# A change to a kernel

A Trainium2 kernel in raw Bass. Each change is traced through the code before it is run; then its result is given, and at the end why.

## The inputs

From the reference program:

~~~python
kernel_name = 'mk_macaron_d1_jaxref_r8_7475c8'
~~~

The reference program's inputs, by name, type and shape:

~~~text
L0_attn_x: float32 [2, 512, 256]
L0_attn_Wq: float32 [256, 128]
L0_attn_Wk: float32 [256, 128]
L0_attn_Wkg1: float32 [256, 16]
L0_attn_Wkg2: float32 [16, 128]
L0_attn_bkg2: float32 [128]
L0_attn_Wv: float32 [256, 256]
L0_attn_Wg: float32 [256, 256]
L0_attn_bg: float32 [256]
L0_attn_Wo: float32 [256, 256]
L0_attn_ln1_w: float32 [256]
L0_attn_ln2_w: float32 [256]
L0_attn_W1: float32 [256, 704]
L0_attn_W3: float32 [256, 704]
L0_attn_W2: float32 [704, 256]
L0_ffn_weight: float32 [256, 256]
L0_ffn_bias: float32 [256]
~~~

## The kernel

This version passes the check below. Parts that the changes do not touch are left out, as marked.

~~~python
from collections import Counter
from contextlib import ExitStack
import numpy as np
import concourse.bass as bass
from concourse import mybir
F32 = mybir.dt.float32
BF16 = mybir.dt.bfloat16
F16 = mybir.dt.float16
ALU = mybir.AluOpType
ACT = mybir.ActivationFunctionType
AX = mybir.AxisListType
P = 128
B, L, D = 2, 512, 256
KC = D // P
H = 16
KD = D // 2 // H
HD = D // H
RANK = 16
HID = 704
FULL = HID // P
LAST = HID - FULL * P
OCT = P // H
QMAX = 127.0
OFFSET = 1536.0
ROUND = 12582912.0 + 0x6600
EPS = 1e-5
NORMALIZER = 16.0
KSCALE = float(D // H) ** -0.5
TABLES = {"exp": "natural_log_exp_and_others", "silu": "silu_and_others"}
TILES = B * L // P
UNITS = [(0, 0, 1), (0, 1, 1), (0, 2, 2), (1, 0, 2), (1, 2, 1), (1, 3, 1)]
NU = len(UNITS)
WIDEST = P * max(count for _, _, count in UNITS)
def whole(block):
    return block.bitcast(F16).rearrange("p (n two) -> p n two", two=2)[:, :, 0]
def batch(u):
    return UNITS[u][0]
def count(u):
    return UNITS[u][2]
def width(u):
    return P * UNITS[u][2]
def first_tile(u):
    b, first, _ = UNITS[u]
    return b * (L // P) + first
def tiles_of(u):
    return first_tile(u), first_tile(u) + count(u)
def tiles(u):
    return slice(*tiles_of(u))
def tokens(u):
    return slice(P * first_tile(u), P * first_tile(u) + width(u))
def own(u):
    _, first, _ = UNITS[u]
    return slice(P * first, P * first + width(u))
ORDER = (0, 2, 4, 6, 1, 3, 5, 7)
GROUP = 4
NG = HD // GROUP
JOINED = [512 // width(u) for u in range(NU)]
SCANS = [HD // n for n in JOINED]
CONTINUED = [u for u in range(NU) if UNITS[u][1]]
SHARED = {5: 0}
BIG = 4000.0
PAIRS = 3
def stages(text):
    return [tuple(int(w) if w.isdigit() else w for w in stage.split()) for stage in text.split(",")]
STAGES = {
    "sync": stages(
        "x 0, x 1, x 2, wload kg, x 3, wload wv, x 4, wload wkq, x 5, wload wgo, wload w13, wload w2, load 0 0, "
        "load 0 2, load 0 4, load 0 6, load 0 1, load 0 3, load 0 5, load 0 7, load 1 0, load 1 2, load 1 4, load "
        "1 6, load 1 1, load 1 3, load 1 5, load 1 7, load 2 0, load 2 2, load 2 4, load 2 6, load 2 1, load 2 3, "
        "load 2 5, load 2 7, load 3 0, load 3 2, load 3 4, load 3 6, load 3 1, load 3 3, load 3 5, load 3 7, load "
        "4 0, load 4 2, load 4 4, load 4 6, load 4 1, load 4 3, load 4 5, load 4 7, load 5 0, load 5 2, load 5 4, "
        "load 5 6, load 5 1, load 5 3, load 5 5, load 5 7, store 0, store 1, store 2, store 3, store 4, store 5"),
    "gpsimd": stages(
        "bias, xb 0, xb 1, xb 2, xb 3, xs 1 0, nbz, wvc, xs 1 1, xs 1 2, nm 0, xb 4, xs 1 3, xs 1 4, nm 1, decay "
        "0, xb 5, kv 0 0, kv 0 2, kv 0 4, kv 0 6, xs 1 5, kv 0 1, nrs 3, kv 0 3, kv 0 5, nm 2, nm 3, decay 1, kv "
        "0 7, nrs 4, kv 1 0, kv 1 2, kv 1 4, kv 1 6, kv 1 1, kv 1 3, kv 1 5, kv 1 7, nm 4, decay 2, kv 2 0, kv 2 "
        "2, kv 2 4, kv 2 6, mrs 0, nrs 5, kv 2 1, kv 2 3, nm 5, skip 0, kv 2 5, kv 2 7, kv 3 0, kv 3 2, decay 3, "
        "kv 3 4, mrs 1, kv 3 6, kv 3 1, kv 3 3, kv 3 5, kv 3 7, kv 4 0, mrs 2, kv 4 2, kv 4 4, kv 4 6, kv 4 1, kv "
        "4 3, kv 4 5, kv 4 7, decay 4, kv 5 0, kv 5 2, kv 5 4, skip 1, skip 2, kv 5 6, kv 5 1, decay 5, kv 5 3, "
        "kv 5 5, kv 5 7, x2b 0, mrs 3, mrs 4, x2b 1, x2b 2, skip 3, mrs 5, skip 4, skip 5, xs 2 0, xs 2 1, xs 2 "
        "2, x2b 3, x2b 4, xs 2 3, x2b 5, xs 2 4, xs 2 5"),
    "vector": stages(
        "consts, stats 1 0, stats 1 1, wmax, wround, wqT, amax 1 0, amax 1 1, stats 1 2, stats 1 3, vsum, ffn 1 "
        "0, stats 1 4, moments 0, amax 1 2, norm1 0, amax 1 3, ffn 1 1, stats 1 5, moments 1, ffn 1 2, amax 1 4, "
        "norm1 1, moments 2, ffn 1 3, norm1 2, amax 1 5, ffn 1 4, moments 3, scan 0 0, moments 4, scan 0 1, qs 0 "
        "0, qs 0 1, scan 0 2, scan 0 3, qs 0 2, qs 0 3, ffn 1 5, carry 1 0, og 0, scan 1 0, scan 1 1, on 0, qs 1 "
        "0, qs 1 1, carry 1 1, res 0, scan 1 2, scan 1 3, qs 1 2, qs 1 3, moments 5, carry 2 0, og 1, scan 2 0, "
        "scan 2 1, on 1, scan 2 2, scan 2 3, res 1, qs 2 0, qs 2 1, carry 2 1, hid 0 0, scan 2 4, hid 0 1, scan 2 "
        "5, hid 0 2, scan 2 6, scan 2 7, qs 2 2, qs 2 3, x2 0, scan 3 0, scan 3 1, stats 2 0, og 2, on 2, qs 3 0, "
        "hid 1 0, scan 3 2, res 2, scan 3 3, hid 1 1, scan 3 4, scan 3 5, scan 3 6, qs 3 1, hid 1 2, scan 3 7, qs "
        "3 2, qs 3 3, carry 4 0, scan 4 0, x2 1, hid 2 0, carry 4 1, scan 4 1, og 3, qs 4 0, scan 4 2, hid 2 1, "
        "on 3, hid 2 2, scan 4 3, res 3, carry 5 0, carry 5 1, qs 4 1, qs 4 2, qs 4 3, stats 2 1, scan 5 0, scan "
        "5 1, og 4, x2 2, amax 2 0, on 4, stats 2 2, qs 5 0, qs 5 1, scan 5 2, res 4, hid 3 0, scan 5 3, hid 3 1, "
        "qs 5 2, qs 5 3, hid 3 2, amax 2 1, amax 2 2, og 5, on 5, x2 3, res 5, hid 4 0, hid 4 1, hid 4 2, stats 2 "
        "3, x2 4, hid 5 0, hid 5 1, stats 2 4, ffn 2 0, hid 5 2, amax 2 3, amax 2 4, ffn 2 1, x2 5, stats 2 5, "
        "ffn 2 2, amax 2 5, ffn 2 3, ffn 2 4, ffn 2 5"),
    "scalar": stages(
        "cen 1 0, cen 1 1, wround, wdiag, round 1 0, round 1 1, wqT, hws, xqT 1 0, xqT 1 1, cen 1 2, cen 1 3, cen "
        "1 4, gw, nrs 0, round 1 2, xnT 1 0, xqT 1 2, v 0, round 1 3, nrs 1, z 0, xqT 1 3, round 1 4, k 0, xnT 1 "
        "1, cen 1 5, xqT 1 4, nrs 2, k 1, z 1, v 1, a 0, xnT 1 2, table silu, g 0, g 1, g 2, round 1 5, xin 0, "
        "norm1 3, v 2, xqT 1 5, xnT 1 3, table exp, a 1, osq 0, z 2, xin 1, rstd 0, k 2, norm1 4, xin 2, xnT 1 4, "
        "k 3, z 3, sq 0, v 3, a 2, v 4, osq 1, k 4, norm2 0, z 4, rstd 1, table silu, g 3, norm1 5, xnT 2 0, g 4, "
        "silu 0 0, xnT 1 5, sq 1, xin 3, silu 0 1, silu 0 2, xin 4, table exp, a 3, v 5, k 5, norm2 1, z 5, osq "
        "2, xnT 2 1, rstd 2, table silu, silu 1 0, silu 1 1, sq 2, norm2 2, g 5, xnT 2 2, silu 1 2, silu 2 0, "
        "table exp, a 4, osq 3, table silu, silu 2 1, table exp, rstd 3, table silu, silu 2 2, table exp, a 5, "
        "cen 2 0, sq 3, norm2 3, osq 4, xin 5, xnT 2 3, cen 2 1, rstd 4, table silu, silu 3 0, sq 4, cen 2 2, "
        "norm2 4, silu 3 1, silu 3 2, osq 5, xnT 2 4, round 2 0, round 2 1, table exp, rstd 5, sq 5, table silu, "
        "silu 4 0, round 2 2, norm2 5, silu 4 1, silu 4 2, xnT 2 5, cen 2 3, xqT 2 0, xqT 2 1, silu 5 0, silu 5 "
        "1, silu 5 2, cen 2 4, round 2 3, xqT 2 2, round 2 4, cen 2 5, xqT 2 3, xqT 2 4, round 2 5, xqT 2 5"),
    "tensor": stages(
        "warm0 14, wquant, wscale, xqT 1 0, xqT 1 1, ffn 1 0, warm 5, gatew, warm 5, xnT 1 0, ffn 1 1, xqT 1 2, v "
        "0, ffn 1 2, kz 0, xqT 1 3, warm 8, xnT 1 1, ffn 1 3, q 0, xqT 1 4, kz 1, q 1, ffn 1 4, v 1, xnT 1 2, g "
        "0, g 1, g 2, v 2, xqT 1 5, xnT 1 3, kz 2, ffn 1 5, sum 0 0, sum 0 1, q 2, var 0, kz 3, wo 0, xnT 1 4, v "
        "3, sum 1 0, v 4, kz 4, sum 1 1, g 3, var 1, q 3, xnT 2 0, wo 1, g 4, xnT 1 5, up 0 0, up 0 1, up 0 2, v "
        "5, kz 5, down 0 0, down 0 1, down 0 2, sum 2 0, sum 2 1, q 4, xnT 2 1, var 2, up 1 0, wo 2, up 1 1, g 5, "
        "down 1 0, down 1 1, xnT 2 2, up 1 2, up 2 0, down 1 2, sum 3 0, sum 3 1, up 2 1, var 3, up 2 2, wo 3, q "
        "5, down 2 0, down 2 1, sum 4 0, sum 4 1, xnT 2 3, down 2 2, var 4, up 3 0, wo 4, up 3 1, up 3 2, sum 5 "
        "0, sum 5 1, xnT 2 4, down 3 0, var 5, down 3 1, down 3 2, wo 5, up 4 0, up 4 1, up 4 2, xnT 2 5, down 4 "
        "0, down 4 1, xqT 2 0, xqT 2 1, down 4 2, up 5 0, up 5 1, ffn 2 0, up 5 2, down 5 0, xqT 2 2, ffn 2 1, "
        "down 5 1, down 5 2, ffn 2 2, xqT 2 3, xqT 2 4, ffn 2 3, ffn 2 4, xqT 2 5, ffn 2 5"),
}
ROTATING = (4, 5, 6, 7)
DECAY_BANK, Q_BANK, O_BANK = 0, 1, 3
def keys_of(s):
    if s[0] in ("sum", "q", "warm", "warm0"):
        return []
    if s[0] == "wquant":
        return [("wqT", k) for k in range(KC)]
    if s[0] == "wscale":
        return [("ws",)]
    if s[0] == "up":
        return [("upa", *s[1:]), ("upb", *s[1:])]
    if s[0] == "down":
        return [("x2", s[1])]
    return [s]
def bank_plan():
# ... lines 137 to 140 left out
    for at, s in enumerate(STAGES["tensor"]):
        def idle():
            return min((number for number in ROTATING if number not in held), key=used.get)
        if s[0] == "warm":
            plan[("warm", at)] = (idle(), 0, last.get(idle()))
        for key in keys_of(s):
            n += 1
            if key not in plan:
# ... lines 149 to 151 left out
                last[number] = key
                held.add(number)
            left[key] -= 1
            used[plan[key][0]] = n
            if not left[key]:
                held.discard(plan[key][0])
    return plan
PLAN = bank_plan()
def macaron_block(nc, x, w_ffn, small, gate, w_v, w_kq, w_go, w_up, w_down, out):
    ctx = ExitStack()
    with ctx:
        def sb(name, shape, dt=F32):
            return ctx.enter_context(nc.sbuf_tensor(name, shape, dt))
        def sem(name):
            return ctx.enter_context(nc.semaphore(name))
        x_in = sb("x_in", [P, TILES, D])
        x1 = sb("x1", [P, TILES, D])
        xin = sb("xin", [P, TILES, D])
        cen = sb("cen", [P, TILES, D])
        xqT = sb("xqT", [P, KC, B * L], BF16)
        xT = sb("xT", [P, KC, B * L])
        k_sb = sb("k_sb", [P, B * L])
        v_sb = sb("v_sb", [P, 2 * B * L])
        lg = sb("lg", [P, 2, WIDEST])
        rl = sb("rl", [P, 2, WIDEST])
        gs = sb("gs", [P, 2 * B * L])
        gl = sb("gl", [P, 2, WIDEST])
        gl_first = sb("gl_first", [P, 2])
        first = sb("first", [P, 2])
        kv = sb("kv", [P, sum(HD * width(u) for u in range(NU) if u not in SHARED)])
        qs = sb("qs", [P, 2, OCT * WIDEST])
        osq = sb("osq", [P, 2, 2 * WIDEST])
        og = sb("og", [P, 2, 2 * WIDEST])
        sil = sb("sil", [P, 2, 2 * WIDEST])
        hid = sb("hid", [P, 2, FULL * WIDEST])
        hid_last = sb("hid_last", [P, 2, WIDEST])
        wv = sb("wv", [P, KC, D])
        wkq = sb("wkq", [P, 2, KC, P])
        wgo = sb("wgo", [P, 4, D])
        gw = sb("gw", [P, KC, P])
        wup = sb("wup", [P, KC, 2 * HID])
        w2 = sb("w2", [P, FULL + 1, D])
        vsum = sb("vsum", [P, KC * H])
        ident = sb("ident", [P, P])
        ident16 = sb("ident16", [P, P], F16)
        ones = sb("ones", [P, P])
        zeros = sb("zeros", [P, 512], BF16)
        headmean = sb("headmean", [P, P])
        pick = sb("pick", [P, 2, 32])
        w_in = sb("w_in", [P, 2, D])
        wqT = sb("wqT", [P, KC, D], BF16)
        wdiag = sb("wdiag", [P, 2, P])
        half_ws = sb("half_ws", [P, D])
        smalls = sb("smalls", [P, 7 + D])
# ... lines 206 to 210 left out
        half_exp = sb("half_exp", [P, 2, 2])
        stats = sb("stats", [P, TILES, 6])
        mv = sb("mv", [P, 3, TILES, 2])
        var = sb("var", [P, 2, TILES])
        amax = sb("amax", [P, 2, TILES])
        xs = sb("xs", [P, 2, TILES])
        inv = sb("inv", [P, 2, TILES])
        nvar = sb("nvar", [P, 2, TILES])
        nrs = sb("nrs", [P, 2, TILES])
        nm = sb("nm", [P, 2, TILES])
        ssum = sb("ssum", [P, TILES])
        mrs = sb("mrs", [P, TILES])
        bank = [ctx.enter_context(nc.psum_tensor(f"bank{i}", [P, 512], F32)) for i in range(8)]
        filled = {i: sem(f"filled{i}") for i in ROTATING}
# ... lines 225 to 233 left out
        scalar_step = sem("scalar_step")
        pool_step = sem("pool_step")
        matrices_ready = sem("matrices_ready")
        wscale_ready = sem("wscale_ready")
# ... lines 238 to 259 left out
        v_ready = sem("v_ready")
        v_spread = [[sem(f"v_spread{i}_{c}") for c in range(OCT)] for i in range(2)]
        k_ready = sem("k_ready")
        q_ready = sem("q_ready")
# ... lines 264 to 268 left out
        first_ready = sem("first_ready")
        xin_ready = sem("xin_ready")
        g_ready = sem("g_ready")
        kv_ready = sem("kv_ready")
        scanned = sem("scanned")
        carried = sem("carried")
# ... lines 275 to 318 left out
        def to_fill(key):
            number, _, former = PLAN[key]
            if former:
                nc.tensor.wait_ge(*emptied_by(former))
                if former[0] == "kz":
                    nc.tensor.wait_ge(rl_ready, former[1] + 1)
            return bank[number], filled[number]
        def complete(eng, key):
            number, fills, _ = PLAN[key]
            eng.wait_ge(filled[number], fills)
            return bank[number]
        def rows_of(a, u):
            b, first, count = UNITS[u]
            return a[b, first * P:(first + count) * P, :].rearrange("(i p) c -> p i c", p=P)
        def all_of(a, u):
            return a[:, tiles(u), :].rearrange("p i c -> p (i c)")
        def gated(u):
            return gs[:, 2 * tokens(u).start:2 * tokens(u).stop]
        def segments(u):
            base = sum(HD * width(v) for v in range(SHARED.get(u, u)))
            return kv[:, base:base + HD * width(u)].rearrange("p (s n) -> p s n", n=width(u))
        def values(u):
            return v_sb[:, 2 * tokens(u).start:2 * tokens(u).stop]
        def nth_pair(u, c):
            return OCT * u + ORDER.index(c) + 1
        def pair(c):
            at = 2 * ORDER.index(c)
            return slice(at, at + 2)
        def quads(g):
            return slice(GROUP * g, GROUP * g + GROUP)
        def products(u, par):
            return qs[:, par, 0:OCT * width(u)].rearrange("p (s n) -> p s n", n=width(u))
        def scans_before(u):
            return sum(SCANS[:u])
        def halves_before(u):
            return 2 * sum(v < u for v in CONTINUED)
# ... lines 355 to 361 left out
        def _(sync):
            for s in STAGES["sync"]:
# ... lines 364 to 380 left out
                elif s[0] == "load":
                    _, u, c = s
                    sync.wait_ge(v_ready, u + 1)
                    if u in SHARED and c == ORDER[0]:
                        former = SHARED[u]
                        sync.wait_ge(qs_ready, NG * (former + 1))
                        sync.wait_ge(carried, halves_before(former + 2))
                    if u >= 2:
                        sync.wait_ge(kv_ready, nth_pair(u - 2, c))
                    n = 2 * width(u)
                    src = values(u)[c::OCT, :]
# ... lines 392 to 399 left out
        def _(pool):
# ... lines 401 to 416 left out
            steps = 0
            def step():
                nonlocal steps
                steps += 1
                return steps
            for s in STAGES["gpsimd"]:
                if s[0] == "bias":
                    pool.wait_ge(small_loaded, 16)
                    pool.tensor_scalar(half_bias[:, :], half_bias[:, :], 0.5, 0.0, ALU.mult, ALU.add
                                       ).then_inc(const_step, 1)
                elif s[0] == "nbz":
                    pool.wait_ge(small_loaded, 16)
                    pool.tensor_scalar(nbz[:, :], bz[:, :], -1.0, 0.0, ALU.mult, ALU.add).then_inc(nbz_ready, 1)
                elif s[0] == "wvc":
                    pool.wait_ge(vsum_ready, 1)
                    for k in range(KC):
                        for t in range(2):
                            half = wv[:, k, t * P:t * P + P].rearrange("p (h c) -> p h c", h=H)
                            ins = pool.tensor_tensor(half, half, vsum[:, k * H:k * H + H].unsqueeze(2).broadcast_to([P, H, OCT]),
                                                     ALU.add)
                        ins.then_inc(wv_ready, 1)
                elif s[0] == "xb":
# ... lines 439 to 441 left out
                    pool.tensor_tensor(x1[:, tiles(u), :], x_in[:, tiles(u), :],
                                       half_bias[:, :].unsqueeze(1).broadcast_to([P, count(u), D]), ALU.add
                                       ).then_inc(xb_ready, 1)
                elif s[0] == "xs":
                    _, st, u = s
                    pool.wait_ge(moments_ready[st], u + 1)
                    pool.tensor_scalar(var[:, st - 1, tiles(u)], mv[:, 2 * st - 2, tiles(u), 1], 1.0, EPS, ALU.mult, ALU.add
                                       ).then_inc(pool_step, 1)
                    pool.wait_ge(pool_step, step())
                    pool.tensor_tensor(var[:, st - 1, tiles(u)], var[:, st - 1, tiles(u)], half_exp[:, 0, 0:count(u)], ALU.pow
                                       ).then_inc(pool_step, 1)
                    pool.wait_ge(pool_step, step())
                    pool.wait_ge(amax_ready[st], u + 1)
                    pool.tensor_tensor(xs[:, st - 1, tiles(u)], amax[:, st - 1, tiles(u)], var[:, st - 1, tiles(u)], ALU.mult
                                       ).then_inc(pool_step, 1)
                    pool.wait_ge(pool_step, step())
                    pool.tensor_scalar(xs[:, st - 1, tiles(u)], xs[:, st - 1, tiles(u)], 1.0 / QMAX, 1e-12, ALU.mult, ALU.max
                                       ).then_inc(xs_ready[st], 1)
                elif s[0] == "nrs":
                    u = s[1]
                    pool.wait_ge(nvar_ready, u + 1)
                    pool.tensor_tensor(nrs[:, :, tiles(u)], nvar[:, :, tiles(u)], half_exp[:, :, 0:count(u)], ALU.pow
                                       ).then_inc(nrs_ready[u], 1)
                elif s[0] == "nm":
                    u = s[1]
                    pool.wait_ge(nrs_ready[u], 1)
                    for r in range(2):
                        ins = pool.tensor_tensor(nm[:, r, tiles(u)], mv[:, 1, tiles(u), 0], nrs[:, r, tiles(u)], ALU.mult)
                    ins.then_inc(pool_step, 1)
                    pool.wait_ge(pool_step, step())
                    pool.tensor_scalar(nm[:, :, tiles(u)], nm[:, :, tiles(u)], -1.0, 0.0, ALU.mult, ALU.add
                                       ).then_inc(nm_ready, 1)
                elif s[0] == "kv":
                    _, u, c = s
                    T = width(u)
                    pool.wait_ge(k_ready, u + 1)
                    pool.wait_ge(v_spread[u % 2][c], 16 * (u // 2 + 1))
                    both = segments(u)[:, pair(c), :]
                    pool.tensor_tensor(both, both, k_sb[:, tokens(u)].unsqueeze(1).broadcast_to([P, 2, T]), ALU.mult
                                       ).then_inc(kv_ready, 1)
                elif s[0] == "decay":
                    u = s[1]
                    T = width(u)
                    pool.wait_ge(rl_ready, u + 1)
                    pool.wait_ge(ln_ready, u + 1)
                    if u >= 2:
                        pool.wait_ge(a_ready, u - 1)
                    pool.tensor_tensor(gl_first[:, u % 2:u % 2 + 1], lg[:, u % 2, 0:1], rl[:, u % 2, 0:1], ALU.add)
                    pool.tensor_tensor(gl[:, u % 2, 1:T], lg[:, u % 2, 1:T], rl[:, u % 2, 1:T], ALU.add
                                       ).then_inc(gl_ready, 1)
                elif s[0] == "mrs":
                    u = s[1]
                    pool.wait_ge(ssum_ready, u + 1)
                    pool.tensor_scalar(mrs[:, tiles(u)], ssum[:, tiles(u)], 1.0 / D, EPS, ALU.mult, ALU.add
                                       ).then_inc(pool_step, 1)
                    pool.wait_ge(pool_step, step())
                    pool.tensor_tensor(mrs[:, tiles(u)], mrs[:, tiles(u)], half_exp[:, 0, 0:count(u)], ALU.pow).then_inc(mrs_ready, 1)
                elif s[0] == "skip":
                    u = s[1]
                    pool.wait_ge(res_ready, u + 1)
                    pool.tensor_tensor(x1[:, tiles(u), :], x1[:, tiles(u), :], xin[:, tiles(u), :], ALU.add
                                       ).then_inc(skip_ready, 1)
                elif s[0] == "x2b":
                    u = s[1]
                    pool.wait_ge(x2_ready, u + 1)
                    pool.wait_ge(const_step, 8)
                    pool.tensor_tensor(xin[:, tiles(u), :], x1[:, tiles(u), :],
                                       half_bias[:, :].unsqueeze(1).broadcast_to([P, count(u), D]), ALU.add
                                       ).then_inc(x2b_ready, 1)
        @block.scalar
        def _(act):
# ... lines 513 to 516 left out
            steps = 0
            def step():
                nonlocal steps
                steps += 1
                return steps
            for s in STAGES["scalar"]:
# ... lines 523 to 558 left out
                elif s[0] == "xqT":
                    _, st, u = s
                    T = width(u)
                    pb = complete(act, s)
                    act.activation(xqT[:, :, tokens(u)], pb[:, 0:KC * T].rearrange("p (k n) -> p k n", k=KC),
                                   ACT.Identity, bias=rounder[:, 1:2]).then_inc(xqT_ready[st], 1)
                elif s[0] == "nrs":
                    u = s[1]
                    act.wait_ge(nvar_ready, u + 1)
                    act.activation(nrs[:, :, tiles(u)], nvar[:, :, tiles(u)], ACT.Ln).then_inc(scalar_step, 1)
                    act.wait_ge(scalar_step, step())
                    act.activation(nrs[:, :, tiles(u)], nrs[:, :, tiles(u)], ACT.Exp, scale=-0.5).then_inc(nrs_ready[u], 1)
                elif s[0] == "norm1":
                    u = s[1]
# ... lines 573 to 577 left out
                elif s[0] == "xnT":
                    _, st, u = s
                    T = width(u)
# ... lines 581 to 587 left out
                elif s[0] == "z":
                    u = s[1]
                    T = width(u)
# ... lines 591 to 602 left out
                elif s[0] == "a":
                    u = s[1]
                    T = width(u)
                    act.wait_ge(gl_ready, u + 1)
                    if u in CONTINUED:
                        if u - 2 in CONTINUED:
                            act.wait_ge(carried, halves_before(u - 1))
                        act.activation(first[:, u % 2:u % 2 + 1], gl_first[:, u % 2:u % 2 + 1], ACT.Exp,
                                       scale=-1.0 / NORMALIZER).then_inc(first_ready, 1)
                    if u:
                        act.wait_ge(scanned, scans_before(u))
                    decays = bank[DECAY_BANK][:, :].rearrange("p (s n) -> p s n", n=T)
                    act.activation(decays, gl[:, u % 2, 0:T].unsqueeze(1).broadcast_to([P, JOINED[u], T]), ACT.Exp,
                                   scale=-1.0 / NORMALIZER).then_inc(a_ready, 1)
                elif s[0] == "v":
                    u = s[1]
                    T = width(u)
                    pb = complete(act, s)
                    act.activation(values(u), pb[:, 0:2 * T], ACT.Copy).then_inc(v_ready, 1)
                elif s[0] == "k":
                    u = s[1]
                    T = width(u)
# ... lines 625 to 633 left out
                elif s[0] == "g":
                    u = s[1]
                    T = width(u)
# ... lines 637 to 641 left out
                elif s[0] == "osq":
                    u = s[1]
                    T = width(u)
# ... lines 645 to 648 left out
                elif s[0] == "rstd":
                    u = s[1]
                    T = width(u)
# ... lines 652 to 661 left out
                elif s[0] == "mrs":
                    u = s[1]
                    act.wait_ge(ssum_ready, u + 1)
                    act.activation(mrs[:, tiles(u)], ssum[:, tiles(u)], ACT.Ln, scale=1.0 / D, bias=epsc[:, :]
                                   ).then_inc(scalar_step, 1)
                    act.wait_ge(scalar_step, step())
                    act.activation(mrs[:, tiles(u)], mrs[:, tiles(u)], ACT.Exp, scale=-0.5).then_inc(mrs_ready, 1)
                elif s[0] == "norm2":
                    u = s[1]
# ... lines 671 to 674 left out
                elif s[0] == "silu":
                    _, u, n = s
                    T = width(u)
# ... lines 678 to 688 left out
        def _(pe):
            def project(dst, weights, u):
                for k in range(KC):
                    mm = pe.matmul(dst, weights[k], xT[:, k, tokens(u)], start=(k == 0), stop=(k == KC - 1))
                return mm
            for at, s in enumerate(STAGES["tensor"]):
# ... lines 695 to 726 left out
                elif s[0] in ("xqT", "xnT"):
                    kind, st, u = s
                    T = width(u)
# ... lines 730 to 756 left out
                elif s[0] == "kz":
                    u = s[1]
                    T = width(u)
# ... lines 760 to 765 left out
                elif s[0] == "v":
                    u = s[1]
                    T = width(u)
# ... lines 769 to 774 left out
                elif s[0] == "q":
                    u = s[1]
                    T = width(u)
# ... lines 778 to 782 left out
                elif s[0] == "g":
                    u = s[1]
                    T = width(u)
# ... lines 786 to 791 left out
                elif s[0] == "sum":
                    _, u, par = s
                    T = width(u)
# ... lines 795 to 804 left out
                elif s[0] == "var":
                    u = s[1]
                    T = width(u)
# ... lines 808 to 813 left out
                elif s[0] == "wo":
                    u = s[1]
                    T = width(u)
# ... lines 817 to 824 left out
                elif s[0] == "up":
                    _, u, n = s
                    T = width(u)
# ... lines 828 to 838 left out
                elif s[0] == "down":
                    _, u, n = s
                    T = width(u)
# ... lines 842 to 860 left out
        def _(dve):
            steps = 0
            def step():
                nonlocal steps
                steps += 1
                return steps
            def moments(src, which, u, done):
                for i in range(*tiles_of(u)):
                    ins = dve.bn_stats(stats[:, i, :], src[:, i, :])
                ins.then_inc(vector_step, 1)
                dve.wait_ge(vector_step, step())
                for i in range(*tiles_of(u)):
                    ins = dve.bn_aggr(mv[:, which, i, :], stats[:, i, :])
                ins.then_inc(done, 1)
            for s in STAGES["vector"]:
                if s[0] == "consts":
                    dve.memset(zeros[:, :], 0.0).then_inc(zeros_ready, 1)
                    dve.wait_ge(const_step, 6)
                    dve.tensor_reduce(headmean[:, 0:H], ident[:, :].rearrange("p (m h) -> p h m", h=H), AX.X, ALU.add
                                      ).then_inc(vector_step, 1)
                    dve.wait_ge(vector_step, step())
                    dve.tensor_scalar(headmean[:, H:P].rearrange("p (m h) -> p m h", h=H),
                                      headmean[:, 0:H].unsqueeze(1).broadcast_to([P, OCT - 1, H]), 1.0 / HD, None,
                                      ALU.mult).then_inc(vector_step, 1)
                    dve.wait_ge(vector_step, step())
                    dve.tensor_copy(headmean[:, 0:H], headmean[:, H:2 * H]).then_inc(matrices_ready, 1)
                    for par in range(2):
# ... lines 888 to 890 left out
                elif s[0] == "wmax":
                    dve.wait_ge(w_loaded, 16)
                    dve.tensor_reduce(wst[:, 0:2], w_in[:, :, :], AX.X, ALU.max, apply_absolute_value=True
                                      ).then_inc(vector_step, 1)
                    dve.wait_ge(vector_step, step())
                    dve.tensor_scalar(wst[:, 2:4], wst[:, 0:2], 1e-8, 1.0 / QMAX, ALU.max, ALU.mult
                                      ).then_inc(vector_step, 1)
                    dve.wait_ge(vector_step, step())
                    dve.reciprocal(wst[:, 4:6], wst[:, 2:4]).then_inc(wscale_ready, 1)
                elif s[0] == "wround":
# ... lines 901 to 903 left out
                elif s[0] == "wqT":
                    pb = complete(dve, ("wqT", 1))
                    dve.tensor_scalar(wqT[:, 1, :], pb[:, 0:D], -OFFSET, None, ALU.add).then_inc(wqT_ready[1], 1)
                elif s[0] == "vsum":
                    dve.wait_ge(loaded["wv"], 16)
# ... lines 909 to 911 left out
                    ins.then_inc(vector_step, 1)
                    dve.wait_ge(vector_step, step())
                    dve.tensor_scalar(vsum[:, :], vsum[:, :], -1.0 / HD, None, ALU.mult).then_inc(vsum_ready, 1)
                elif s[0] == "stats":
                    _, st, u = s
# ... lines 917 to 921 left out
                elif s[0] == "cen":
# ... lines 923 to 925 left out
                    for i in range(*tiles_of(u)):
                        ins = dve.tensor_scalar(cen[:, i, :], src[:, i, :], mv[:, 2 * st - 2, i, 0:1], -1.0,
                                                ALU.subtract, ALU.mult)
                    ins.then_inc(centered[st], 1)
                elif s[0] == "xqT":
                    _, st, u = s
                    T = width(u)
                    pb = complete(dve, s)
                    dve.tensor_scalar(xqT[:, :, tokens(u)], pb[:, 0:KC * T].rearrange("p (k n) -> p k n", k=KC),
                                      -OFFSET, None, ALU.add).then_inc(xqT_ready[st], 1)
                elif s[0] == "xnT":
                    _, st, u = s
                    T = width(u)
# ... lines 939 to 941 left out
                    for k in range(KC):
                        ins = dve.tensor_scalar(xT[:, k, tokens(u)], pb[:, k * T:k * T + T],
                                                lnw[:, st - 1, k:k + 1], None, ALU.mult)
                    ins.then_inc(xT_ready[st], 1)
                elif s[0] == "v":
                    u = s[1]
                    T = width(u)
                    pb = complete(dve, s)
                    dve.tensor_copy(values(u), pb[:, 0:2 * T]).then_inc(v_ready, 1)
                elif s[0] == "amax":
                    _, st, u = s
                    dve.wait_ge(centered[st], u + 1)
                    dve.tensor_reduce(amax[:, st - 1, tiles(u)], cen[:, tiles(u), :], AX.X, ALU.max,
                                      apply_absolute_value=True).then_inc(amax_ready[st], 1)
                    dve.wait_ge(amax_ready[st], u + 1)
                    dve.reciprocal(inv[:, st - 1, tiles(u)], amax[:, st - 1, tiles(u)]).then_inc(vector_step, 1)
                    dve.wait_ge(vector_step, step())
                    dve.tensor_scalar(inv[:, st - 1, tiles(u)], inv[:, st - 1, tiles(u)], -QMAX, -EPS ** -0.5 * 1e12,
                                      ALU.mult, ALU.max).then_inc(inv_ready[st], 1)
                elif s[0] == "round":
                    _, st, u = s
                    dve.wait_ge(inv_ready[st], u + 1)
                    for i in range(*tiles_of(u)):
                        ins = dve.tensor_scalar(cen[:, i, :], cen[:, i, :], inv[:, st - 1, i:i + 1], ROUND,
                                                ALU.mult, ALU.add)
                    ins.then_inc(xq_ready[st], 1)
                elif s[0] == "ffn":
                    _, st, u = s
                    pb = complete(dve, s)
# ... lines 971 to 973 left out
                    for i in range(count(u)):
                        tile = first_tile(u) + i
                        ins = dve.scalar_tensor_tensor(out=pb[:, i * D:i * D + D], in0=pb[:, i * D:i * D + D],
                                                       scalar=xs[:, st - 1, tile:tile + 1], in1=half_ws[:, :],
                                                       op0=ALU.mult, op1=ALU.mult)
                    ins.then_inc(vector_step, 1)
                    dve.wait_ge(vector_step, step())
                    if st == 1:
                        dve.wait_ge(xb_ready, u + 1)
                        base, dst = x1, x1
                    else:
                        dve.wait_ge(x2b_ready, u + 1)
                        base, dst = xin, x_in
                    dve.tensor_tensor(all_of(dst, u), all_of(base, u), pb[:, 0:count(u) * D], ALU.add
                                      ).then_inc(ffn_done[st], 1)
                elif s[0] == "moments":
                    u = s[1]
                    dve.wait_ge(ffn_done[1], u + 1)
                    moments(x1, 1, u, vector_step)
                    dve.wait_ge(vector_step, step())
                    dve.tensor_scalar(nvar[:, 0, tiles(u)], mv[:, 1, tiles(u), 1], EPS, None, ALU.add)
                    dve.tensor_scalar(nvar[:, 1, tiles(u)], mv[:, 1, tiles(u), 1], 1.0 + EPS, EPS * EPS,
                                      ALU.mult, ALU.add).then_inc(nvar_ready, 1)
                elif s[0] == "norm1":
                    u = s[1]
                    dve.wait_ge(nrs_ready[u], 1)
                    for i in range(*tiles_of(u)):
                        ins = dve.tensor_scalar(cen[:, i, :], x1[:, i, :], mv[:, 1, i, 0:1],
                                                nrs[:, 1, i:i + 1], ALU.subtract, ALU.mult)
                    ins.then_inc(xn_ready[1][u], 1)
                elif s[0] == "carry":
                    _, u, half = s
                    cols = slice(half * HD // 2, (half + 1) * HD // 2)
                    dve.wait_ge(first_ready, CONTINUED.index(u) + 1)
                    dve.wait_ge(kv_ready, OCT * u + OCT // 2 * (half + 1))
                    dve.wait_ge(scanned, scans_before(u - 1) + SCANS[u - 1] // 2 * (half + 1))
                    dve.scalar_tensor_tensor(out=segments(u)[:, cols, 0], in0=segments(u - 1)[:, cols, width(u - 1) - 1],
                                             scalar=first[:, u % 2:u % 2 + 1], in1=segments(u)[:, cols, 0],
                                             op0=ALU.mult, op1=ALU.add).then_inc(carried, 1)
                elif s[0] == "scan":
                    _, u, g = s
                    n = JOINED[u]
                    dve.wait_ge(a_ready, u + 1)
                    if u in CONTINUED:
                        dve.wait_ge(carried, halves_before(u) + 2 * g // SCANS[u] + 1)
                    else:
                        dve.wait_ge(kv_ready, OCT * u + n // 2 * (g + 1))
                    slot = segments(u)[:, n * g:n * g + n, :].rearrange("p s n -> p (s n)")
                    dve.tensor_tensor_scan(slot, bank[DECAY_BANK][:, :], slot, 0.0, ALU.mult, ALU.add
                                           ).then_inc(scanned, 1)
                elif s[0] == "qs":
                    _, u, g = s
                    T = width(u)
                    par, half = divmod(g, 2)
                    dve.wait_ge(q_ready, u + 1)
                    dve.wait_ge(scanned, scans_before(u) + SCANS[u] // NG * (g + 1))
                    if u:
                        dve.wait_ge(summed, 2 * u - 1 + par)
                    query = bank[Q_BANK + u % 2][:, 0:T].unsqueeze(1).broadcast_to([P, GROUP, T])
                    dve.tensor_tensor(products(u, par)[:, quads(half), :], segments(u)[:, quads(g), :], query,
                                      ALU.mult).then_inc(qs_ready, 1)
                elif s[0] == "og":
                    u = s[1]
                    T = width(u)
# ... lines 1038 to 1040 left out
                    dve.wait_ge(g_ready, u + 1)
                    dve.tensor_tensor(og[:, u % 2, 0:2 * T], gated(u), bank[O_BANK][:, 0:2 * T], ALU.mult
                                      ).then_inc(og_ready, 1)
                elif s[0] == "on":
                    u = s[1]
                    T = width(u)
# ... lines 1047 to 1049 left out
                    rstd = bank[number][:, 0:T].unsqueeze(1).broadcast_to([P, 2, T])
                    rows = og[:, u % 2, 0:2 * T].rearrange("p (t n) -> p t n", t=2)
                    dve.tensor_tensor(rows, rows, rstd, ALU.mult).then_inc(on_ready, 1)
                elif s[0] == "res":
                    u = s[1]
                    pb = complete(dve, ("wo", u))
                    dve.wait_ge(xin_ready, u + 1)
                    dve.tensor_tensor(all_of(xin, u), all_of(xin, u), pb[:, 0:count(u) * D], ALU.add
                                      ).then_inc(res_ready, 1)
                elif s[0] == "hid":
                    _, u, n = s
                    T = width(u)
                    i = PAIRS * u + n
                    if u >= 2:
                        complete(dve, ("x2", u - 2))
                    dve.wait_ge(silu_ready, i + 1)
                    pb = complete(dve, ("upb", u, n))
                    if n < PAIRS - 1:
                        dve.tensor_tensor(hid[:, u % 2, 2 * n * T:2 * n * T + 2 * T], sil[:, i % 2, 0:2 * T],
                                          pb[:, 0:2 * T], ALU.mult).then_inc(hid_ready, 1)
                    else:
                        pa = complete(dve, ("upa", u, n))
                        dve.tensor_tensor(hid[:, u % 2, 2 * n * T:2 * n * T + T], sil[:, i % 2, 0:T], pb[:, 0:T], ALU.mult)
                        dve.tensor_tensor(hid_last[LAST:P, u % 2, 0:T], sil[LAST:P, i % 2, T:2 * T],
                                          pa[LAST:P, T:2 * T], ALU.mult).then_inc(hid_ready, 1)
                elif s[0] == "x2":
                    u = s[1]
                    pb = complete(dve, ("x2", u))
                    dve.wait_ge(skip_ready, u + 1)
                    dve.tensor_tensor(all_of(x1, u), all_of(x1, u), pb[:, 0:count(u) * D], ALU.add
                                      ).then_inc(x2_ready, 1)
def rows(w):
    return w.reshape(-1, P, w.shape[1]).transpose(1, 0, 2)
def by_column(w):
    return w.reshape(-1, H, HD).transpose(0, 2, 1).reshape(-1, D)
def by_halves(w):
    return w.reshape(-1, H, 2, OCT).transpose(0, 2, 1, 3).reshape(-1, D)
def laid_out(L0_attn_x, L0_attn_Wq, L0_attn_Wk, L0_attn_Wkg1, L0_attn_Wkg2, L0_attn_bkg2, L0_attn_Wv, L0_attn_Wg,
             L0_attn_bg, L0_attn_Wo, L0_attn_ln1_w, L0_attn_ln2_w, L0_attn_W1, L0_attn_W3, L0_attn_W2,
# ... lines 1089 to 1108 left out
def kernel(**inputs):
    import concourse.bacc as bacc
    from concourse.bass_utils import run_bass_kernel_spmd
    nc = bacc.Bacc("TRN2", target_bir_lowering=False, num_devices=1)
    arrays = laid_out(**{name: np.asarray(a) for name, a in inputs.items()})
    args = [nc.dram_tensor(name, a.shape, mybir.dt.from_np(a.dtype), kind="ExternalInput").ap()
            for name, a in arrays.items()]
    out = nc.dram_tensor("out", (B, L, D), F32, kind="ExternalOutput").ap()
    macaron_block(nc, *args, out)
    r = run_bass_kernel_spmd(nc, [arrays], core_ids=[0])
    return r.results[0]["out"]
~~~

## The check

Each version is built for the chip and then run in the instruction-level simulator with its race detector on. The run must end, and the outputs must be finite and agree with the reference within bounds. A version can fail by a data race, a semaphore race, a deadlock, NaN or inf, wrong values, a read of memory that it has not written, or a refusal by the build. The simulator fills memory that was never written with NaN and refuses most reads of bytes that still belong to an earlier tile.

## Change 1, to the kernel above

~~~diff
--- before.py
+++ after.py
@@ -73,27 +73,27 @@
     "gpsimd": stages(
         "bias, xb 0, xb 1, xb 2, xb 3, xs 1 0, nbz, wvc, xs 1 1, xs 1 2, nm 0, xb 4, xs 1 3, xs 1 4, nm 1, decay "
         "0, xb 5, kv 0 0, kv 0 2, kv 0 4, kv 0 6, xs 1 5, kv 0 1, nrs 3, kv 0 3, kv 0 5, nm 2, nm 3, decay 1, kv "
-        "0 7, nrs 4, kv 1 0, kv 1 2, kv 1 4, kv 1 6, kv 1 1, kv 1 3, kv 1 5, kv 1 7, nm 4, decay 2, kv 2 0, kv 2 "
-        "2, kv 2 4, kv 2 6, mrs 0, nrs 5, kv 2 1, kv 2 3, nm 5, skip 0, kv 2 5, kv 2 7, kv 3 0, kv 3 2, decay 3, "
-        "kv 3 4, mrs 1, kv 3 6, kv 3 1, kv 3 3, kv 3 5, kv 3 7, kv 4 0, mrs 2, kv 4 2, kv 4 4, kv 4 6, kv 4 1, kv "
-        "4 3, kv 4 5, kv 4 7, decay 4, kv 5 0, kv 5 2, kv 5 4, skip 1, skip 2, kv 5 6, kv 5 1, decay 5, kv 5 3, "
-        "kv 5 5, kv 5 7, x2b 0, mrs 3, mrs 4, x2b 1, x2b 2, skip 3, mrs 5, skip 4, skip 5, xs 2 0, xs 2 1, xs 2 "
-        "2, x2b 3, x2b 4, xs 2 3, x2b 5, xs 2 4, xs 2 5"),
+        "0 7, nrs 4, kv 1 0, kv 1 2, kv 1 4, kv 1 6, kv 1 1, kv 1 3, kv 1 5, kv 1 7, carry 1 0, carry 1 1, nm 4, "
+        "decay 2, kv 2 0, kv 2 2, kv 2 4, kv 2 6, mrs 0, nrs 5, kv 2 1, kv 2 3, nm 5, skip 0, kv 2 5, kv 2 7, "
+        "carry 2 0, carry 2 1, kv 3 0, kv 3 2, decay 3, kv 3 4, mrs 1, kv 3 6, kv 3 1, kv 3 3, kv 3 5, kv 3 7, kv "
+        "4 0, mrs 2, kv 4 2, kv 4 4, kv 4 6, kv 4 1, kv 4 3, kv 4 5, kv 4 7, carry 4 0, carry 4 1, decay 4, kv 5 "
+        "0, kv 5 2, kv 5 4, skip 1, skip 2, kv 5 6, kv 5 1, decay 5, kv 5 3, kv 5 5, kv 5 7, carry 5 0, carry 5 "
+        "1, x2b 0, mrs 3, mrs 4, x2b 1, x2b 2, skip 3, mrs 5, skip 4, skip 5, xs 2 0, xs 2 1, xs 2 2, x2b 3, x2b "
+        "4, xs 2 3, x2b 5, xs 2 4, xs 2 5"),
     "vector": stages(
         "consts, stats 1 0, stats 1 1, wmax, wround, wqT, amax 1 0, amax 1 1, stats 1 2, stats 1 3, vsum, ffn 1 "
         "0, stats 1 4, moments 0, amax 1 2, norm1 0, amax 1 3, ffn 1 1, stats 1 5, moments 1, ffn 1 2, amax 1 4, "
         "norm1 1, moments 2, ffn 1 3, norm1 2, amax 1 5, ffn 1 4, moments 3, scan 0 0, moments 4, scan 0 1, qs 0 "
-        "0, qs 0 1, scan 0 2, scan 0 3, qs 0 2, qs 0 3, ffn 1 5, carry 1 0, og 0, scan 1 0, scan 1 1, on 0, qs 1 "
-        "0, qs 1 1, carry 1 1, res 0, scan 1 2, scan 1 3, qs 1 2, qs 1 3, moments 5, carry 2 0, og 1, scan 2 0, "
-        "scan 2 1, on 1, scan 2 2, scan 2 3, res 1, qs 2 0, qs 2 1, carry 2 1, hid 0 0, scan 2 4, hid 0 1, scan 2 "
-        "5, hid 0 2, scan 2 6, scan 2 7, qs 2 2, qs 2 3, x2 0, scan 3 0, scan 3 1, stats 2 0, og 2, on 2, qs 3 0, "
-        "hid 1 0, scan 3 2, res 2, scan 3 3, hid 1 1, scan 3 4, scan 3 5, scan 3 6, qs 3 1, hid 1 2, scan 3 7, qs "
-        "3 2, qs 3 3, carry 4 0, scan 4 0, x2 1, hid 2 0, carry 4 1, scan 4 1, og 3, qs 4 0, scan 4 2, hid 2 1, "
-        "on 3, hid 2 2, scan 4 3, res 3, carry 5 0, carry 5 1, qs 4 1, qs 4 2, qs 4 3, stats 2 1, scan 5 0, scan "
-        "5 1, og 4, x2 2, amax 2 0, on 4, stats 2 2, qs 5 0, qs 5 1, scan 5 2, res 4, hid 3 0, scan 5 3, hid 3 1, "
-        "qs 5 2, qs 5 3, hid 3 2, amax 2 1, amax 2 2, og 5, on 5, x2 3, res 5, hid 4 0, hid 4 1, hid 4 2, stats 2 "
-        "3, x2 4, hid 5 0, hid 5 1, stats 2 4, ffn 2 0, hid 5 2, amax 2 3, amax 2 4, ffn 2 1, x2 5, stats 2 5, "
-        "ffn 2 2, amax 2 5, ffn 2 3, ffn 2 4, ffn 2 5"),
+        "0, qs 0 1, scan 0 2, scan 0 3, qs 0 2, qs 0 3, ffn 1 5, og 0, scan 1 0, scan 1 1, on 0, qs 1 0, qs 1 1, "
+        "res 0, scan 1 2, scan 1 3, qs 1 2, qs 1 3, moments 5, og 1, scan 2 0, scan 2 1, on 1, scan 2 2, scan 2 "
+        "3, res 1, qs 2 0, qs 2 1, hid 0 0, scan 2 4, hid 0 1, scan 2 5, hid 0 2, scan 2 6, scan 2 7, qs 2 2, qs "
+        "2 3, x2 0, scan 3 0, scan 3 1, stats 2 0, og 2, on 2, qs 3 0, hid 1 0, scan 3 2, res 2, scan 3 3, hid 1 "
+        "1, scan 3 4, scan 3 5, scan 3 6, qs 3 1, hid 1 2, scan 3 7, qs 3 2, qs 3 3, scan 4 0, x2 1, hid 2 0, "
+        "scan 4 1, og 3, qs 4 0, scan 4 2, hid 2 1, on 3, hid 2 2, scan 4 3, res 3, qs 4 1, qs 4 2, qs 4 3, stats "
+        "2 1, scan 5 0, scan 5 1, og 4, x2 2, amax 2 0, on 4, stats 2 2, qs 5 0, qs 5 1, scan 5 2, res 4, hid 3 "
+        "0, scan 5 3, hid 3 1, qs 5 2, qs 5 3, hid 3 2, amax 2 1, amax 2 2, og 5, on 5, x2 3, res 5, hid 4 0, hid "
+        "4 1, hid 4 2, stats 2 3, x2 4, hid 5 0, hid 5 1, stats 2 4, ffn 2 0, hid 5 2, amax 2 3, amax 2 4, ffn 2 "
+        "1, x2 5, stats 2 5, ffn 2 2, amax 2 5, ffn 2 3, ffn 2 4, ffn 2 5"),
     "scalar": stages(
         "cen 1 0, cen 1 1, wround, wdiag, round 1 0, round 1 1, wqT, hws, xqT 1 0, xqT 1 1, cen 1 2, cen 1 3, cen "
         "1 4, gw, nrs 0, round 1 2, xnT 1 0, xqT 1 2, v 0, round 1 3, nrs 1, z 0, xqT 1 3, round 1 4, k 0, xnT 1 "
@@ -178,6 +178,7 @@
         gl = sb("gl", [P, 2, WIDEST])
         gl_first = sb("gl_first", [P, 2])
         first = sb("first", [P, 2])
+        brought = sb("brought", [P, 2, HD])
         kv = sb("kv", [P, sum(HD * width(u) for u in range(NU) if u not in SHARED)])
         qs = sb("qs", [P, 2, OCT * WIDEST])
         osq = sb("osq", [P, 2, 2 * WIDEST])
@@ -479,6 +480,17 @@
                     both = segments(u)[:, pair(c), :]
                     pool.tensor_tensor(both, both, k_sb[:, tokens(u)].unsqueeze(1).broadcast_to([P, 2, T]), ALU.mult
                                        ).then_inc(kv_ready, 1)
+                elif s[0] == "carry":
+                    _, u, half = s
+                    cols = slice(half * HD // 2, (half + 1) * HD // 2)
+                    pool.wait_ge(first_ready, CONTINUED.index(u) + 1)
+                    pool.wait_ge(kv_ready, OCT * u + OCT // 2 * (half + 1))
+                    pool.wait_ge(scanned, scans_before(u - 1) + SCANS[u - 1] // 2 * (half + 1))
+                    pool.tensor_scalar(brought[:, u % 2, cols], segments(u - 1)[:, cols, width(u - 1) - 1],
+                                       first[:, u % 2:u % 2 + 1], 0.0, ALU.mult, ALU.add).then_inc(pool_step, 1)
+                    pool.wait_ge(pool_step, step())
+                    pool.tensor_tensor(segments(u)[:, cols, 0], segments(u)[:, cols, 0], brought[:, u % 2, cols], ALU.add
+                                       ).then_inc(carried, 1)
                 elif s[0] == "decay":
                     u = s[1]
                     T = width(u)
@@ -1001,15 +1013,6 @@
                         ins = dve.tensor_scalar(cen[:, i, :], x1[:, i, :], mv[:, 1, i, 0:1],
                                                 nrs[:, 1, i:i + 1], ALU.subtract, ALU.mult)
                     ins.then_inc(xn_ready[1][u], 1)
-                elif s[0] == "carry":
-                    _, u, half = s
-                    cols = slice(half * HD // 2, (half + 1) * HD // 2)
-                    dve.wait_ge(first_ready, CONTINUED.index(u) + 1)
-                    dve.wait_ge(kv_ready, OCT * u + OCT // 2 * (half + 1))
-                    dve.wait_ge(scanned, scans_before(u - 1) + SCANS[u - 1] // 2 * (half + 1))
-                    dve.scalar_tensor_tensor(out=segments(u)[:, cols, 0], in0=segments(u - 1)[:, cols, width(u - 1) - 1],
-                                             scalar=first[:, u % 2:u % 2 + 1], in1=segments(u)[:, cols, 0],
-                                             op0=ALU.mult, op1=ALU.add).then_inc(carried, 1)
                 elif s[0] == "scan":
                     _, u, g = s
                     n = JOINED[u]
~~~

### Trace

1. The diff, hunk by hunk.
 - The `gpsimd` stage list gains `carry 1 0, carry 1 1` after `kv 1 7`, `carry 2 0, carry 2 1` after `kv 2 7`, `carry 4 0, carry 4 1` after `kv 4 7`, and `carry 5 0, carry 5 1` after `kv 5 7`.
 - The `vector` list loses its eight carries.
 - A new SBUF tensor `brought` is `[P, 2, HD]`, fp32.
 - The Pool branch gains a `carry`: it waits on `first_ready`, `kv_ready` and `scanned`, writes `brought`, steps `pool_step`, then adds into column 0 of `segments(u)` and increments `carried`.
 - The Vector `carry` branch is removed, with its three waits and its increment of `carried`.

2. Constants. `UNITS` gives widths 128, 128, 256, 256, 128, 128. `CONTINUED` holds the units whose first tile is not 0: [1, 2, 4, 5]. `JOINED` = [4, 4, 2, 2, 4, 4] and `SCANS` = [4, 4, 8, 8, 4, 4], so `scans_before` is 0, 4, 8, 16, 24, 28 for units 0 to 5. `halves_before` is 0, 0, 2, 4, 4, 6.

3. Space. `brought` takes 2 × 16 × 4 = 128 bytes per partition. The printed tensors sum to roughly 206,900 bytes, `kv` being 57,344 of them, against about 212,800 usable. Lines 206 to 210 are left out, so the full total cannot be formed; growth of 128 bytes is small.

4. Operands. Is the new pair legal on Pool? All of it is fp32 in SBUF: `segments(u - 1)[:, cols, width(u - 1) - 1]` is [128, 8] with a strided free dimension, `first[:, u % 2:u % 2 + 1]` is a [P, 1] scalar, and `brought[:, u % 2, cols]` is [128, 8]. None lies in PSUM, which the Trainium skill's GPSIMD reference forbids to this engine. The arithmetic is old × first + 0.0, then the addition, which matches the removed fused instruction.

5. Is `brought` written before it is read? The `tensor_scalar` increments `pool_step`, and `pool.wait_ge(pool_step, step())` stands between it and the `tensor_tensor`. Reuse of a slot: carry 4 rewrites the slot of carry 2. Carry 4 waits for scans of unit 3, and these follow on Vector the scans of unit 2, which waited for `carried` 3 and 4. Ordered. Carry 5 after carry 1 is ordered in the same way.

6. Reads and writes of `kv`. Column 0 of unit u is written by Pool `kv` products; the carry waits for `kv_ready` ≥ 8u + 4(half + 1), so 12 and 16 for unit 1. The scan of unit 1 waits for `carried` ≥ 0 + 2g//4 + 1: 1, 1, 2, 2 for g = 0 to 3, and each carry half covers 8 columns, that is two scans of 4. The load of unit 5 over unit 0's bytes waits for `carried` ≥ `halves_before(2)` = 2, which comes after both reads of `segments(0)`. Memory ordering survives the move.

7. Now progress, since a Pool wait holds every later Pool stage. Carry 1 0 needs `first_ready` ≥ 1, from `a 1`. That needs `gl_ready` ≥ 2, from `decay 1`. On Pool `decay 1` stands before `kv 0 7`, ahead of carry 1 0. It also needs `scanned` ≥ 4 (`a` waits for `scans_before(1)`), from unit 0's scans, which need only the `kv 0` products and `a 0`. This one can proceed.

8. Carry 2 0 needs `first_ready` ≥ 2, from `a 2`, which needs `gl_ready` ≥ 3. `decay 2` stands just after `nm 4`, ahead of all `kv 2` stages and so of the carry. `a 2` also needs `scanned` ≥ 8: unit 1's scans need `carried` 1 and 2, from earlier Pool stages. `mrs 0`, `nrs 5`, `nm 5` and `skip 0` all precede it, so the Scalar and Vector work in front of `a 2` is not starved by this carry on the printed lines.

9. Carry 4 0, at `kv 4 7, carry 4 0, carry 4 1, decay 4`. It waits for:
 - `first_ready` ≥ `CONTINUED.index(4) + 1` = 3;
 - `kv_ready` ≥ 32 + 4 = 36;
 - `scanned` ≥ 16 + 4 = 20.
 The printed increment of `first_ready` is in Scalar `a`, once per continued unit: `a 1` gives 1, `a 2` gives 2, `a 3` gives none because 3 is not in `CONTINUED`, and `a 4` gives 3. So carry 4 0 needs `a 4`.

10. What does `a 4` need? It opens with `act.wait_ge(gl_ready, u + 1)`, that is `gl_ready` ≥ 5, before the `first` activation. `gl_ready` rises once per `decay`: decays 0 to 3 give 4. The fifth increment belongs to `decay 4`, which stands behind carry 4 0 and carry 4 1 in the Pool stream. Pool cannot reach it while held at `first_ready` ≥ 3.

11. Can anything break the circle? In the old version `carry 4 0` sat on Vector, so Pool could run `decay 4` meanwhile. No printed Scalar line increments `first_ready` ahead of the `gl_ready` wait, and no other printed line increments `gl_ready`. The left-out Pool setup at lines 401 to 416 is not guessed at; the diff does not touch it. Chain: Pool carry 4 0 → `first_ready` 3 → Scalar `a 4` → `gl_ready` 5 → Pool `decay 4`, behind carry 4 0. The cycle is closed and does not depend on timing.

12. Carry 5 for comparison: `decay 5` stands before `kv 5 3`, ahead of carry 5 0, so its own order would be sound; only unit 4 is reversed. Behind the block, Vector stops at `scan 4 0` on `a_ready` ≥ 5, and Sync cannot reach the stores.

13. Weighing. Steps 4 to 6 leave no race or illegal operand earlier in the run, and the space growth is slight. The circle at unit 4 is met on every schedule. The forecast is a hang with Pool at `carry 4 0` and Scalar at `a 4`.

Verdict before the run: it deadlocks (chance of passing: 2 in 100).

### Result

The version deadlocked.

~~~text
DeadlockException: Deadlock detected!
simulate(): machine quiescent with 21 timeline(s) still parked — deadlock:
  Core 0: ACT waits for PL, PL waits for ACT.
  Core 0: ACT is stuck at I-952 (EventSemaphore, just before kernel.py:622): gl_ready (Sem198) is 4 and must be >= 5. PL I-536 (TensorTensor, kernel.py:502) would add 1, but comes 8 instructions after I-522, where PL is stuck; 1 more instruction would add to it.
  Core 0: PL is stuck at I-522 (EventSemaphore, just before kernel.py:489): first_ready (Sem200) is 2 and must be >= 3. ACT I-953 (Activation, kernel.py:622) would add 1, but comes 1 instruction after I-952, where ACT is stuck; 1 more instruction would add to it.
  Core 0: PE is stuck at I-1585 (Matmult, kernel.py:704): hid_ready (Sem218) is 6 and must be >= 7. DVE I-2255 (TensorTensor, kernel.py:1071) would add 1, but comes 5 instructions after I-2247, where DVE is stuck; 11 more instructions would add to it.
  Core 0: SP is stuck at I-196 (DMACopy, kernel.py:398): ffn2_done (Sem152) is 0 and must be >= 1. DVE I-2437 (TensorTensor, kernel.py:999) would add 1, but comes 110 instructions after I-2247, where DVE is stuck; 5 more instructions would add to it.
  Core 0: DVE is stuck at I-
~~~

## Trying a fix

Steps 9 to 11 found this fault. PL I-522 is `carry 4 0`, holding `first_ready` at 2 of 3; ACT I-952 is `a 4`, holding `gl_ready` at 4 of 5. A repair can put `decay 4` before both unit 4 carries; the other units already have that order.

~~~diff
--- before.py
+++ after.py
@@ -77,5 +77,5 @@
         "decay 2, kv 2 0, kv 2 2, kv 2 4, kv 2 6, mrs 0, nrs 5, kv 2 1, kv 2 3, nm 5, skip 0, kv 2 5, kv 2 7, "
         "carry 2 0, carry 2 1, kv 3 0, kv 3 2, decay 3, kv 3 4, mrs 1, kv 3 6, kv 3 1, kv 3 3, kv 3 5, kv 3 7, kv "
-        "4 0, mrs 2, kv 4 2, kv 4 4, kv 4 6, kv 4 1, kv 4 3, kv 4 5, kv 4 7, carry 4 0, carry 4 1, decay 4, kv 5 "
+        "4 0, mrs 2, kv 4 2, kv 4 4, kv 4 6, kv 4 1, kv 4 3, kv 4 5, kv 4 7, decay 4, carry 4 0, carry 4 1, kv 5 "
         "0, kv 5 2, kv 5 4, skip 1, skip 2, kv 5 6, kv 5 1, decay 5, kv 5 3, kv 5 5, kv 5 7, carry 5 0, carry 5 "
         "1, x2b 0, mrs 3, mrs 4, x2b 1, x2b 2, skip 3, mrs 5, skip 4, skip 5, xs 2 0, xs 2 1, xs 2 2, x2b 3, x2b "
~~~

`decay 4` asks for `a_ready` 3, given by `a 2`, and lifts `gl_ready` to 5, so `a 4` can release `carry 4 0`. The remaining risk is a later circle at unit 5: `carry 5 0` needs `scan 4 1`, behind `x2 1` and so `skip 1`, but Pool runs `skip 1` and `decay 5` earlier. No space or count changes. A race hidden behind the block remains possible but looks unlikely. Chance of passing: 91 in 100.

The patched version passed the check.

The pass confirms that moving `decay 4` ahead of both unit 4 carries is enough, and that no second fault stood behind the hang in the simulated run; the patched version was not run on a chip. The patch cures the fault: every wait and increment stays, and all eight carries remain on Pool. It gives up no part of the change, and no other unit shows the reversed order.

## Why change 1 failed

The deciding rule comes from the code and the message: each stream runs its waits in program order, so a wait on Pool holds back the increments of every later Pool stage. Before the change the carries stood on Vector, and Pool could go on to `decay 4`. A chip would hang too (not run); the Trainium skill's page on debugging hangs names unsatisfiable semaphore waits as a cause.

The trace in hindsight. The forecast of a hang was right, by the true cause; steps 9 and 10 decided it.

Step 12 is false in "Sync cannot reach the stores". SP is stuck at the DMACopy I-196 with `ffn2_done` 0 against 1. No printed `load` line waits on that semaphore, and the stage after `load 5 7` is `store 0`, so Sync most likely reached the first store and parked there.

The same step's claim that Vector stops at `scan 4 0` fits `hid_ready` 6, but the message is cut before the DVE wait.

Step 7 overstates what carry 1 0 needs. In `a 1` the `first` activation, which raises `first_ready`, stands before the wait for `scanned` ≥ 4, and carry 1 0 itself waits for `scanned` ≥ 2. Its conclusion, that this carry can proceed, still holds.

The doubt about space in step 3 is settled, since the failing and the patched version were both built with `brought`.

To carry over. When a waiting stage is moved to another engine's in-order list, follow each semaphore it awaits back through the other engines, for every unit, and check that no producer in that chain stands later in the same list.
